# A change to a kernel

A Trainium2 kernel in raw Bass. Each change is traced through the code before it is run; then its result is given, and at the end why.

## The inputs

The reference program's inputs, by name, type and shape:

~~~text
dense_ctx: float32 [1024, 16]
ids: int32 [1024, 39]
tbl_0: float32 [12500, 16]
tbl_1: float32 [12500, 16]
tbl_2: float32 [125000, 16]
tbl_3: float32 [12500, 16]
tbl_4: float32 [1000, 16]
tbl_5: float32 [1250, 16]
tbl_6: float32 [1250, 16]
tbl_7: float32 [12500, 16]
tbl_8: float32 [1250, 16]
tbl_9: float32 [12500, 16]
tbl_10: float32 [125000, 16]
tbl_11: float32 [125000, 16]
tbl_12: float32 [12500, 16]
tbl_13: float32 [1000, 16]
tbl_14: float32 [125000, 16]
tbl_15: float32 [125000, 16]
tbl_16: float32 [125000, 16]
tbl_17: float32 [1000, 16]
tbl_18: float32 [125000, 16]
tbl_19: float32 [1250, 16]
tbl_20: float32 [1250, 16]
tbl_21: float32 [12500, 16]
tbl_22: float32 [1000, 16]
tbl_23: float32 [1000, 16]
tbl_24: float32 [1000, 16]
tbl_25: float32 [1000, 16]
tbl_26: float32 [12500, 16]
tbl_27: float32 [125000, 16]
tbl_28: float32 [1250, 16]
tbl_29: float32 [125000, 16]
tbl_30: float32 [1000, 16]
tbl_31: float32 [1250, 16]
tbl_32: float32 [1000, 16]
tbl_33: float32 [12500, 16]
tbl_34: float32 [12500, 16]
tbl_35: float32 [12500, 16]
tbl_36: float32 [1250, 16]
tbl_37: float32 [1250, 16]
tbl_38: float32 [125000, 16]
W_top1: float32 [400, 512]
b_top1: float32 [512]
W_top2: float32 [512, 256]
b_top2: float32 [256]
W_top3: float32 [256, 1]
L0_rec_f0: float32 [1521, 128]
L0_rec_f1: float32 [4992, 128]
L0_rec_f2: float32 [4992, 128]
~~~

## The kernel

This version passes the check below. Parts that the changes do not touch are left out, as marked.

~~~python
import concourse.bass as bass
from concourse import mybir
from contextlib import ExitStack
FP32 = mybir.dt.float32
F32R = mybir.dt.float32r
I32 = mybir.dt.int32
ALU = mybir.AluOpType
ACT = mybir.ActivationFunctionType
AX = mybir.AxisListType
B, F, D, H = 1024, 39, 16, 128
N1, N2, ND = 512, 256, 16
P = 128
BLK_B = P // D
TILE_B = 4 * BLK_B
QUADS = B // P
TILES, BLOCKS = 4, 16
COLS = 4 * P
REP = 3
FX = F + 1
KPART = REP * F
SHIFTS = F // 2 + 1
PAIRK = (SHIFTS + REP - 1) // REP
LAST_ROWS = (SHIFTS - REP * (PAIRK - 1)) * F
XT_ROWS = 2 * F
X_STEP = XT_ROWS
X_LOADS, WIDE_STORES, DIAG_LOADS = 1, 3, BLK_B
PIECES = 10
A_PIECES = [0, 2, 4, 6, 8]
D_PIECES = [1, 3, 5, 7, 9]
D_OPS = sum(min(4, F - 4 * q) for q in D_PIECES)
PARTS = 4 * len(A_PIECES)
WARM_UP = 14
TREE = 3
BANKS = 5
S_PAIR = [3 + 4 * k for k in range(PAIRK)]
S_HIGH = [x + 1 for x in S_PAIR]
S_LOW = [x + 2 for x in S_PAIR]
S_SUM = [x + 7 for x in S_PAIR]
S_G = [2, 12, 22, 32]
S_G_FIRST = [2, 12, 22, 38]
# ... lines 41 to 47 left out
S_Y = 55
G_LAG = 3
Q_HALVE, Q_FINISH = 7, 8
FIELDS = 4
GATHERS = (F + FIELDS - 1) // FIELDS
WIDE = F + 20
S_X = [14, 20, 30, 20]
def rows_of(k):
    return KPART if k < PAIRK - 1 else LAST_ROWS
def cin_kernel(nc, t, out):
    ctx = ExitStack()
    with ctx:
        def sb(name, shape, dt=FP32):
            return ctx.enter_context(nc.sbuf_tensor(name, shape, dt))
        def bank(name):
            return ctx.enter_context(nc.psum_tensor(name, [P, 512], FP32))
        def sem(name):
            return ctx.enter_context(nc.semaphore(name))
# ... lines 66 to 68 left out
        w1_hi = sb("w1_hi", [P, F * H], F32R)
        w1_lo = sb("w1_lo", [P, F * H], F32R)
        w2 = sb("w2", [P, F, H])
        wt1 = sb("wt1", [P, 4, N1])
        wt2 = sb("wt2", [P, N1 // P, N2])
        wt3 = sb("wt3", [P, N2 // P])
        bt1 = sb("bt1", [P, N1 // P])
        bt2 = sb("bt2", [P, N2 // P])
        dense = sb("dense", [P, B])
        ids = sb("ids", [P, B // TILE_B, GATHERS], I32)
        first_row = sb("first_row", [P, GATHERS], I32)
        rows = [sb(f"rows{i}", [P, GATHERS], I32) for i in range(2)]
        emb = [sb(f"emb{i}", [P, GATHERS, D]) for i in range(2)]
        x_cols = [sb(f"x_cols{i}", [P, 4, FX]) for i in range(TILES)]
        x_rep = [sb(f"x_rep{i}", [KPART, COLS]) for i in range(2)]
        partners = [sb(f"partners{i}", [KPART, PAIRK, COLS]) for i in range(2)]
        pairs = [sb(f"pairs{i}", [KPART, COLS]) for i in range(2)]
# ... lines 86 to 92 left out
        x_diag = [sb(f"x_diag{i}", [P, 4, BLK_B, FX]) for i in range(2)]
        G = sb("G", [P, TILES, FX, TILE_B])
# ... lines 95 to 99 left out
        pieces = [bank(f"pieces{i}") for i in range(BANKS)]
        xbank = bank("xbank")
        cur1_bank = bank("cur1_bank")
        gbank = bank("gbank")
        h_sums = [xbank[:, m * P:(m + 1) * P] for m in range(N1 // P)]
        h1_last = [pieces[m][:, 0:P] for m in range(N1 // P)]
        h2_last = [pieces[4][:, m * P:(m + 1) * P] for m in range(N2 // P)]
        w0_raw = partners[1][:, 0:2, :].rearrange("p j c -> p (j c)")[:, 0:PAIRK * H].rearrange(
            "p (k m) -> p k m", m=H)
        w0_swapped = partners[1][:, 2:4, :].rearrange("p j c -> p (j c)")[:, 0:PAIRK * H].rearrange(
            "p (k m) -> p k m", m=H)
        w1_raw = [(parts[i][:, 0:n, :], slice(i * PARTS * H, (i * PARTS + n) * H))
                  for i, n in ((0, PARTS), (1, F - PARTS))]
        shift_rows = G[0:F].rearrange("p t f b -> p (t f b)")[:, 0:PAIRK * KPART].rearrange(
            "p (k r) -> p k r", r=KPART)
        x_wide = t["x_wide"]
        const_loaded = sem("const_loaded")
        w0_loaded = sem("w0_loaded")
        w1_loaded = sem("w1_loaded")
        top_loaded = sem("top_loaded")
        ids_loaded = sem("ids_loaded")
        first_row_loaded = sem("first_row_loaded")
        zeros_set = sem("zeros_set")
        w0_summed = sem("w0_summed")
        w0_hi_ready = sem("w0_hi_ready")
        w0_lo_ready = sem("w0_lo_ready")
        w1_hi_ready = sem("w1_hi_ready")
        w1_lo_ready = sem("w1_lo_ready")
        gathered = [sem(f"gathered{i}") for i in range(2)]
        rows_ready = sem("rows_ready")
        ones_set = sem("ones_set")
        x_rep_loaded = [sem(f"x_rep_loaded{i}") for i in range(2)]
        transposed = sem("transposed")
        x_cols_ready = sem("x_cols_ready")
        first_partners = sem("first_partners")
        wide_stored = sem("wide_stored")
        partners_loaded = [sem(f"partners_loaded{i}") for i in range(2)]
        pairs_ready = sem("pairs_ready")
        pairs_hi_ready = sem("pairs_hi_ready")
        pairs_lo_ready = sem("pairs_lo_ready")
        pairs_used = sem("pairs_used")
        cur1_hi_ready = sem("cur1_hi_ready")
# ... lines 142 to 150 left out
        diag_cleared = sem("diag_cleared")
# ... lines 152 to 163 left out
        block = ctx.enter_context(nc.Block())
        def wait(eng, s, value):
            if not isinstance(value, int) or value > 0:
                eng.wait_ge(s, value)
        def value(eng, v):
            if not isinstance(v, int):
                eng.compute_val(v)
            return v
        def over_quads(eng, quad):
            for u in range(QUADS):
                quad(u, u == 0, u == QUADS - 1)
        @block.sync
        def _(sp):
            sp.dma_start(ids[:], t["ids"]).then_inc(ids_loaded, 16)
            sp.dma_start(first_row[:], t["first_row"]).then_inc(first_row_loaded, 16)
            for part, cols in w1_raw:
                sp.dma_start(part, t["w1"][cols, :].rearrange("(f g) m -> g f m", g=H)).then_inc(w1_loaded, 16)
            sp.dma_start(ident[:], t["ident"]).then_inc(const_loaded, 16)
            sp.dma_start(shift_rows, t["shift_rows"]).then_inc(const_loaded, 16)
            whole = KPART * (PAIRK - 1)
            sp.dma_start(w0_raw[:, 0:PAIRK - 1, :],
                         t["w0"][0:whole, :].rearrange("(k p) m -> p k m", p=KPART)).then_inc(w0_loaded, 16)
            sp.dma_start(w0_raw[0:LAST_ROWS, PAIRK - 1, :], t["w0"][whole:, :]).then_inc(w0_loaded, 16)
            sp.dma_start(w0_swapped[F:KPART, 0, :], t["w0_swapped"][0:KPART - F, :]).then_inc(w0_loaded, 16)
            sp.dma_start(w0_swapped[:, 1:PAIRK - 1, :], t["w0_swapped"][KPART - F:whole - F, :].rearrange(
                "(k p) m -> p k m", p=KPART)).then_inc(w0_loaded, 16)
            sp.dma_start(w0_swapped[0:LAST_ROWS, PAIRK - 1, :], t["w0_swapped"][whole - F:, :]
                         ).then_inc(w0_loaded, 16)
            def store_tile(tile, i):
                gathers = value(sp, (tile - i % 2) * GATHERS * 8 + GATHERS * 16)
                flat = x_wide[bass.ds(tile, 1), :, :]
                src = emb[i % 2]
                sp.wait_ge(gathered[i % 2], gathers)
                whole = bass.AP(flat.tensor, flat.offset, [[D, P], [FIELDS * COLS, GATHERS], [1, D]])
                sp.dma_start(whole, src[:]).then_inc(wide_stored, 16)
                some = bass.AP(flat.tensor, flat.offset + (F + 1) * COLS, [[D, (FIELDS - 1) * TILE_B], [1, D]])
                sp.dma_start(some, src[TILE_B:P, 0, :]).then_inc(wide_stored, 16)
                more = bass.AP(flat.tensor, flat.offset + (F + FIELDS) * COLS, [[D, P], [FIELDS * COLS, 4], [1, D]])
                sp.dma_start(more, src[:, 1:5, :]).then_inc(wide_stored, 16)
            def load_x(tile, i):
                stored = value(sp, (tile + 1) * WIDE_STORES * 16)
                used, turned = value(sp, (tile - 1) * PAIRK), value(sp, tile - 1)
                wait(sp, pairs_ready, used)
                wait(sp, x_cols_ready, turned)
                sp.wait_ge(wide_stored, stored)
                first = x_wide[bass.ds(tile, 1), 0:F, :].rearrange("o r c -> (o r) c")
                for r in range(REP):
                    sp.dma_start(x_rep[i % 2][r * F:(r + 1) * F, :], first).then_inc(x_rep_loaded[i % 2], 16)
            def load_partners(tile, i):
                for r in range(REP):
                    steps = len(range(r, SHIFTS, REP))
                    first = x_wide[bass.ds(tile, 1), r:r + F, :].rearrange("o r c -> (o r) c")
                    src = bass.AP(first.tensor, first.offset, [[COLS, F], [REP * COLS, steps], [1, COLS]])
                    sp.dma_start(partners[i % 2][r * F:(r + 1) * F, 0:steps, :], src
                                 ).then_inc(partners_loaded[i % 2], 16)
            def load_diag(tile, i):
                turned, used = value(sp, tile + 1), value(sp, (tile - 1) * 4)
                sp.wait_ge(x_cols_ready, turned)
                wait(sp, g_ready, used)
                for b in range(BLK_B):
                    at = slice(b * D, (b + 1) * D)
                    sp.dma_start(x_diag[i % 2][at, :, b, :], x_cols[i][at]).then_inc(x_diag_loaded[i % 2], 16)
            store_tile(0, 0)
            load_x(0, 0)
            sp.dma_start(w2[:], t["w2"].rearrange("(f g) m -> g f m", g=H)).then_inc(top_loaded, 16)
            sp.dma_start(wt1[:], t["wt1"].rearrange("(k p) n -> p k n", p=P)).then_inc(top_loaded, 16)
            sp.dma_start(wt2[:], t["wt2"].rearrange("(k p) n -> p k n", p=P)).then_inc(top_loaded, 16)
            sp.dma_start(wt3[:], t["wt3"]).then_inc(top_loaded, 16)
            sp.dma_start(bt1[:], t["bt1"]).then_inc(top_loaded, 16)
            sp.dma_start(bt2[:], t["bt2"]).then_inc(top_loaded, 16)
            sp.dma_start(dense[:], t["dense"]).then_inc(top_loaded, 16)
            store_tile(1, 1)
            load_x(1, 1)
            sp.wait_ge(w0_lo_ready, 1)
            load_partners(1, 1)
            sp.wait_ge(diag_cleared, 2)
            load_diag(0, 0)
            def quad(u, first, last):
                for i in range(TILES):
                    tile, ahead = u * TILES + i, not (last and i >= TILES - 2)
                    if ahead:
                        store_tile(tile + 2, (i + 2) % TILES)
                        load_x(tile + 2, (i + 2) % TILES)
                        load_partners(tile + 2, (i + 2) % TILES)
                    if not (last and i == TILES - 1):
                        load_diag(tile + 1, (i + 1) % TILES)
            over_quads(sp, quad)
            sp.wait_ge(y_copied, QUADS)
            sp.dma_start(out, y).then_inc(out_stored, 16)
            sp.wait_ge(out_stored, 16)
        @block.gpsimd
        def _(pool):
            def find_rows(tile, i):
                wait(pool, gathered[i % 2], value(pool, (tile - i % 2) * GATHERS * 8))
                wait(pool, wide_stored, value(pool, (tile - 1) * WIDE_STORES * 16))
                pool.tensor_tensor(rows[i % 2][:], ids[:, bass.ds(tile, 1), :].rearrange("p o j -> p (o j)"),
                                   first_row[:], ALU.add).then_inc(rows_ready, 1)
                pool.wait_ge(rows_ready, value(pool, tile + 1))
            def gather(tile, i, j):
                pool.indirect_dma_start(
                    emb[i % 2][:, j, :], None, t["table"],
                    bass.IndirectOffsetOnAxis(ap=rows[i % 2][:, j:j + 1], axis=0)).then_inc(gathered[i % 2], 16)
            def add_parts(u, n):
                g, v, out4 = u * BLOCKS + n, parts[n % 2], tails[n % 2]
                pool.wait_ge(prod_done, (g + 1) * len(A_PIECES))
                pool.wait_ge(acc_done, (g + 1) * D_OPS)
                pool.tensor_tensor(v[:, 0:8], v[:, 0:8], v[:, 8:16], ALU.add).then_inc(tree_done, 1)
                pool.wait_ge(tree_done, g * TREE + 1)
                pool.tensor_tensor(v[:, 0:4], v[:, 0:4], v[:, 4:8], ALU.add).then_inc(tree_done, 1)
                wait(pool, cur2_ready, g - 1)
                pool.wait_ge(tree_done, g * TREE + 2)
                pool.tensor_tensor(out4[:], v[:, 0:4], v[:, 16:20], ALU.add).then_inc(tree_done, 1)
            pool.wait_ge(ids_loaded, 16)
            pool.wait_ge(first_row_loaded, 16)
            for tile in range(2):
                find_rows(tile, tile)
                for j in range(GATHERS):
                    gather(tile, tile, j)
                if tile == 0:
                    for i in range(2):
                        pool.memset(x_diag[i][:], 0.0).then_inc(diag_cleared, 1)
                    for i in range(TILES):
                        pool.memset(x_cols[i][:, :, F:FX], 1.0).then_inc(ones_set, 1)
            find_rows(2, 2)
            for j in range(GATHERS):
                gather(2, 2, j)
            find_rows(3, 3)
            def quad(u, first, last):
                for n in range(BLOCKS):
                    i, k = n // 4, n % 4
                    tile = u * TILES + i + 3
                    if not (last and i >= 1):
                        for j in range(GATHERS * k // 4, GATHERS * (k + 1) // 4):
                            gather(tile, i + 3, j)
                    if k == 3 and not last:
                        find_rows(tile + 1, i + 4)
                    if not (last and n == BLOCKS - 1):
                        add_parts(u, n)
            over_quads(pool, quad)
        @block.scalar
        def _(act):
            def weigh_piece(u, n, q):
                g, i = u * BLOCKS + n, A_PIECES.index(q)
                k = g * len(A_PIECES) + i
                if i == 0:
                    wait(act, tree_done, (g - 1) * TREE)
                    act.wait_ge(x_cols_ready, u * TILES + n // 4 + 1)
                act.wait_ge(l2a_ready, k + 1)
                src = pieces[(n * PIECES + q) % BANKS]
                for r in range(4):
# ... lines 314 to 317 left out
            def copy_x_cols(tile, i):
                act.wait_ge(transposed, tile + 1)
                wait(act, acc_done, (tile - 3) * 4 * D_OPS)
                if i >= 2:
                    wait(act, x_diag_loaded[i % 2], (tile - i) // 2 * 16 * DIAG_LOADS)
                else:
                    wait(act, x_diag_loaded[i % 2], (tile - i - 2) // 2 * 16 * DIAG_LOADS)
                src = xbank[:, 0:4 * X_STEP].rearrange("p (j f) -> p j f", f=X_STEP)
                nc.scalar.activation(x_cols[i][:, :, 0:F], src[:, :, 0:F], ACT.Copy).then_inc(x_cols_ready, 1)
            def take_pairs_high(tile, i, k):
                g, buf, rows = tile * PAIRK + k, (i * PAIRK + k) % 2, rows_of(k)
                act.wait_ge(pairs_ready, g + 1)
                wait(act, pairs_used, g - 1)
                nc.scalar.activation(pairs_hi[buf][0:rows, :], pairs[buf][0:rows, :], ACT.Copy
                                     ).then_inc(pairs_hi_ready, 1)
            def copy_cur1_hi(tile, i):
                act.wait_ge(pairs_used, (tile + 1) * PAIRK)
                wait(act, l2d_ready, (tile - 1) * 4 * len(D_PIECES))
                nc.scalar.activation(cur1_hi[i % 2][:], cur1_bank[:], ACT.Copy).then_inc(cur1_hi_ready, 1)
            def copy_g(u, n):
                g = u * BLOCKS + n
                act.wait_ge(g_ready, g + 1)
                if n == 0:
                    wait(act, l3_copied, u)
                dst = G[:, n // 4, :, (n % 4) * BLK_B:(n % 4 + 1) * BLK_B]
                nc.scalar.activation(dst, gbank[:, 0:FX * BLK_B].rearrange("p (b f) -> p f b", f=FX),
                                     ACT.Copy).then_inc(g_copied, 1)
            def copy_l3(u):
                act.wait_ge(l3_ready, u + 1)
                wait(act, y_ready, u)
                nc.scalar.activation(sum2.rearrange("p (t b) -> p t b", b=TILE_B), G[:, :, F, :], ACT.Copy)
                nc.scalar.activation(sum3, xbank[:, 0:P], ACT.Copy).then_inc(l3_copied, 1)
            def relu1(u, half, sums=h_sums):
                act.wait_ge(top_loaded, 7 * 16)
                act.wait_ge(h1_ready, u + 1)
                wait(act, h2_ready, u)
                for m in range(half * N1 // P // 2, (half + 1) * N1 // P // 2):
                    last = nc.scalar.activation(h1[:, m, :], sums[m], ACT.Relu,
                                                bias=bt1[:, m:m + 1])
                last.then_inc(h1_copied, 1)
            def relu2(u, sums=h_sums):
                act.wait_ge(h2_ready, u + 1)
                act.wait_ge(h1_ready, u + 1)
                for m in range(N2 // P):
                    last = nc.scalar.activation(h2[:, m, :], sums[m], ACT.Relu,
                                                bias=bt2[:, m:m + 1])
                last.then_inc(h2_copied, 1)
            def copy_y(u):
                act.wait_ge(y_ready, u + 1)
                nc.scalar.activation(sum1[0:1, bass.ds(u * P, P)], xbank[0:1, 0:P], ACT.Copy).then_inc(y_copied, 1)
            act.wait_ge(w1_loaded, 2 * 16)
            for part, cols in w1_raw:
                last = nc.scalar.activation(w1_hi[:, cols], part.rearrange("p f m -> p (f m)"), ACT.Copy)
            last.then_inc(w1_hi_ready, 1)
            act.wait_ge(w0_summed, 1)
            nc.scalar.activation(w0_hi[:, 0:PAIRK - 1, :], w0_raw[:, 0:PAIRK - 1, :], ACT.Copy)
            nc.scalar.activation(w0_hi[0:LAST_ROWS, PAIRK - 1, :], w0_raw[0:LAST_ROWS, PAIRK - 1, :], ACT.Copy
                                 ).then_inc(w0_hi_ready, 1)
            act.wait_ge(ones_set, TILES)
            copy_x_cols(0, 0)
            for k in range(PAIRK):
                take_pairs_high(0, 0, k)
            copy_cur1_hi(0, 0)
            act.wait_ge(w1_lo_ready, 1)
            def quad(u, first, last):
                for i in range(TILES):
                    tile, more = u * TILES + i, not (last and i == TILES - 1)
                    for s in range(4 * PIECES):
                        n, q = 4 * i + s // PIECES, s % PIECES
                        if q in A_PIECES:
                            weigh_piece(u, n, q)
                        if more and s in S_HIGH:
                            take_pairs_high(tile + 1, i + 1, S_HIGH.index(s))
                        if more and s == S_X[i] + 1:
                            copy_x_cols(tile + 1, (i + 1) % TILES)
                        if s - 1 in (S_G_FIRST if i == 0 else S_G):
                            if n >= G_LAG:
                                copy_g(u, n - G_LAG)
                            elif not first:
                                copy_g(u - 1, BLOCKS + n - G_LAG)
                        at = 4 * PIECES * i + s
                        if not first:
                            if at == S_L3_COPY:
                                copy_l3(u - 1)
                            if at in S_RELU1:
                                relu1(u - 1, S_RELU1.index(at))
                            if at == S_RELU2:
                                relu2(u - 1)
                            if at - 1 == S_Y:
                                copy_y(u - 1)
                        if more and s == S_SUM[-1] + 1:
                            copy_cur1_hi(tile + 1, i + 1)
# ... lines 410 to 419 left out
        def _(dve):
            def sum_piece(u, n, q):
                g, i = u * BLOCKS + n, D_PIECES.index(q)
                if i == 0:
                    dve.wait_ge(prod_done, g * len(A_PIECES) + 1)
                dve.wait_ge(l2d_ready, g * len(D_PIECES) + i + 1)
                src = pieces[(n * PIECES + q) % BANKS]
                for r in range(min(4, F - 4 * q)):
                    f, e = 4 * q + r, 4 * i + r
                    acc = parts[n % 2][:, r, :]
                    if i > 0 and r % 2 == 0:
                        dve.wait_ge(acc_done, g * D_OPS + min(e - 2, D_OPS))
                    nc.vector.scalar_tensor_tensor(acc, src[:, r * H:(r + 1) * H], x_cols[n // 4][:, n % 4, f:f + 1],
                                                   acc, ALU.mult, ALU.add).then_inc(acc_done, 1)
            def make_pairs(tile, i, k):
                g, buf, rows = tile * PAIRK + k, (i * PAIRK + k) % 2, rows_of(k)
                if k == 0:
                    dve.wait_ge(x_rep_loaded[i % 2], (tile - i % 2) * 8 * REP + 16 * REP)
                    dve.wait_ge(partners_loaded[i % 2], (tile - i % 2) * 8 * REP + i % 2 * 16 * REP)
                wait(dve, pairs_lo_ready, g - 1)
                nc.vector.tensor_tensor(pairs[buf][0:rows, :], partners[i % 2][0:rows, k, :], x_rep[i % 2][0:rows, :],
                                        ALU.mult).then_inc(pairs_ready, 1)
            def make_first_pairs(k):
                rows = rows_of(k)
                dve.wait_ge(x_rep_loaded[0], 16 * REP)
                dve.wait_ge(first_partners, k + 1)
                wait(dve, pairs_lo_ready, k - 1)
                nc.vector.tensor_tensor(pairs[k % 2][0:rows, :], pieces[k % BANKS][0:rows, :], x_rep[0][0:rows, :],
                                        ALU.mult).then_inc(pairs_ready, 1)
            def take_pairs_low(tile, i, k):
                g, buf, rows = tile * PAIRK + k, (i * PAIRK + k) % 2, rows_of(k)
                dve.wait_ge(pairs_hi_ready, g + 1)
                wait(dve, pairs_used, g - 1)
                nc.vector.tensor_tensor(pairs_lo[buf][0:rows, :], pairs[buf][0:rows, :],
                                        pairs_hi[buf][0:rows, :].bitcast(FP32), ALU.subtract
                                        ).then_inc(pairs_lo_ready, 1)
            def take_cur1(tile, col, i):
                dve.wait_ge(cur1_hi_ready, tile + 1)
                nc.vector.tensor_tensor(cur1_lo[i % 2][:], cur1_bank[:], cur1_hi[i % 2][:].bitcast(FP32),
                                        ALU.subtract).then_inc(cur1_lo_ready, 1)
                nc.vector.tensor_reduce(sum1[:, bass.ds(col, TILE_B)],
                                        cur1_bank[:].rearrange("p (b d) -> p b d", d=D), AX.X, ALU.add
                                        ).then_inc(sum1_ready, 1)
            def add_last_parts():
                g, v, out4 = QUADS * BLOCKS - 1, parts[(BLOCKS - 1) % 2], tails[(BLOCKS - 1) % 2]
                dve.wait_ge(prod_done, (g + 1) * len(A_PIECES))
                dve.wait_ge(acc_done, (g + 1) * D_OPS)
                nc.vector.tensor_tensor(v[:, 0:8], v[:, 0:8], v[:, 8:16], ALU.add).then_inc(tree_done, 1)
                dve.wait_ge(tree_done, g * TREE + 1)
                nc.vector.tensor_tensor(v[:, 0:4], v[:, 0:4], v[:, 4:8], ALU.add).then_inc(tree_done, 1)
                dve.wait_ge(cur2_ready, g - 1)
                dve.wait_ge(tree_done, g * TREE + 2)
                nc.vector.tensor_tensor(out4[:], v[:, 0:4], v[:, 16:20], ALU.add).then_inc(tree_done, 1)
            def halve_tails(u, n):
                g, v = u * BLOCKS + n, tails[n % 2]
                dve.wait_ge(tree_done, (g + 1) * TREE)
                nc.vector.tensor_tensor(v[:, 0:2], v[:, 0:2], v[:, 2:4], ALU.add).then_inc(halved, 1)
            def finish_cur2(u, n):
                g, v = u * BLOCKS + n, tails[n % 2]
                wait(dve, g_ready, g - 1)
                dve.wait_ge(halved, g + 1)
                nc.vector.tensor_tensor(cur2[n % 2][:], v[:, 0], v[:, 1], ALU.add).then_inc(cur2_ready, 1)
            nc.vector.memset(w0_swapped[0:F, 0, :], 0.0).then_inc(zeros_set, 1)
            dve.wait_ge(w0_loaded, 5 * 16)
            dve.wait_ge(zeros_set, 1)
            for rows, ks in ((KPART, slice(0, PAIRK - 1)), (LAST_ROWS, slice(PAIRK - 1, PAIRK))):
                last = nc.vector.tensor_tensor(w0_raw[0:rows, ks, :], w0_raw[0:rows, ks, :], w0_swapped[0:rows, ks, :],
                                               ALU.add)
            last.then_inc(w0_summed, 1)
            dve.wait_ge(w0_hi_ready, 1)
            for rows, ks in ((KPART, slice(0, PAIRK - 1)), (LAST_ROWS, slice(PAIRK - 1, PAIRK))):
                last = nc.vector.tensor_tensor(w0_lo[0:rows, ks, :], w0_raw[0:rows, ks, :],
                                               w0_hi[0:rows, ks, :].bitcast(FP32), ALU.subtract)
            last.then_inc(w0_lo_ready, 1)
            dve.wait_ge(w1_hi_ready, 1)
            for part, cols in w1_raw:
                last = nc.vector.tensor_tensor(w1_lo[:, cols], part.rearrange("p f m -> p (f m)"),
                                               w1_hi[:, cols].bitcast(FP32), ALU.subtract)
            last.then_inc(w1_lo_ready, 1)
            make_first_pairs(0)
            for k in range(1, PAIRK):
                make_first_pairs(k)
                take_pairs_low(0, 0, k - 1)
            take_pairs_low(0, 0, PAIRK - 1)
            take_cur1(0, 0, 0)
            def quad(u, first, last):
                for i in range(TILES):
                    tile, more = u * TILES + i, not (last and i == TILES - 1)
                    for s in range(4 * PIECES):
                        n, q = 4 * i + s // PIECES, s % PIECES
                        if q in D_PIECES:
                            sum_piece(u, n, q)
                        if q in (Q_HALVE, Q_FINISH):
                            step = halve_tails if q == Q_HALVE else finish_cur2
                            if n >= 2:
                                step(u, n - 2)
                            elif not first:
                                step(u - 1, BLOCKS + n - 2)
                        if more and s in S_PAIR:
                            make_pairs(tile + 1, i + 1, S_PAIR.index(s))
                        if more and s in S_LOW:
                            take_pairs_low(tile + 1, i + 1, S_LOW.index(s))
                        if more and s == S_SUM[-1] + 2:
                            take_cur1(tile + 1, (tile + 1) * TILE_B, i + 1)
# ... lines 524 to 530 left out
        def _(pe):
            def transpose_x(tile, i, first=True):
                pe.wait_ge(x_rep_loaded[i % 2], (tile - i % 2) * 8 * REP + 16 * REP)
                wait(pe, x_cols_ready, tile)
                if i == 2 and not first:
                    pe.wait_ge(y_copied, (tile - i) // TILES)
                for j in range(4):
                    last = nc.tensor.transpose(xbank[:, j * X_STEP:(j + 1) * X_STEP],
                                               x_rep[i % 2][0:XT_ROWS, j * P:(j + 1) * P], ident[0:XT_ROWS, 0:XT_ROWS])
                last.then_inc(transposed, 1)
            def shift_first(k):
                if k == 0:
                    pe.wait_ge(x_rep_loaded[0], 16 * REP)
                wait(pe, pairs_ready, k - BANKS + 1)
                nc.tensor.matmul(pieces[k % BANKS][0:rows_of(k), :], shift_rows[:, k, 0:rows_of(k)], x_rep[0][0:F, :],
                                 start=True, stop=True).then_inc(first_partners, 1)
            def sum_pairs(tile, i, k):
                g, buf, rows = tile * PAIRK + k, (i * PAIRK + k) % 2, rows_of(k)
                pe.wait_ge(pairs_lo_ready, g + 1)
                if k == 0:
                    wait(pe, cur1_lo_ready, tile)
                    wait(pe, sum1_ready, tile)
                hi, lo = pairs_hi[buf][0:rows, :], pairs_lo[buf][0:rows, :]
                nc.tensor.matmul(cur1_bank[:], w0_hi[0:rows, k, :], hi, start=k == 0, stop=False)
                nc.tensor.matmul(cur1_bank[:], w0_lo[0:rows, k, :], hi, start=False, stop=False)
                nc.tensor.matmul(cur1_bank[:], w0_hi[0:rows, k, :], lo, start=False, stop=k == PAIRK - 1
                                 ).then_inc(pairs_used, 1)
            def layer2_piece(u, n, q):
# ... lines 559 to 561 left out
                if back in D_PIECES:
                    wait(pe, acc_done, g * D_OPS + min(4 * (D_PIECES.index(back) + 1), D_OPS))
                else:
                    wait(pe, prod_done, g * len(A_PIECES) + A_PIECES.index(back) + 1)
                lo, hi = cur1_lo[n // 4 % 2], cur1_hi[n // 4 % 2]
                cols = slice(n % 4 * P, (n % 4 + 1) * P)
# ... lines 568 to 572 left out
            def make_g(u, n):
                g = u * BLOCKS + n
                pe.wait_ge(cur2_ready, g + 1)
                if n % 4 == 0:
                    tile = u * TILES + n // 4
                    pe.wait_ge(x_diag_loaded[n // 4 % 2], (tile - n // 4 % 2) * 8 * DIAG_LOADS + 16 * DIAG_LOADS)
                wait(pe, g_copied, g)
                nc.tensor.matmul(gbank[:, 0:FX * BLK_B], cur2[n % 2][:], x_diag[n // 4 % 2][:, n % 4].rearrange("p b f -> p (b f)"),
                                 start=True, stop=True).then_inc(g_ready, 1)
            def layer3(u, step, tiles):
                if step == 0:
                    pe.wait_ge(top_loaded, 7 * 16)
                    pe.wait_ge(g_copied, (u + 1) * BLOCKS)
                    pe.wait_ge(x_cols_ready, tiles)
                for f in range(step * L3_STEP, (step + 1) * L3_STEP):
                    last = nc.tensor.matmul(xbank[:, 0:P], w2[:, f, :], G[:, :, f, :], start=f == 0, stop=f == F - 1)
                if step == F // L3_STEP - 1:
                    last.then_inc(l3_ready, 1)
            def top1_early(u, m, sums):
                dst, ms = sums[m], slice(m * P, (m + 1) * P)
                if m == 0:
                    pe.wait_ge(sum1_ready, (u + 1) * TILES)
                nc.tensor.matmul(dst, wt1[:, 0, ms], sum1[:, bass.ds(u * P, P)], start=True, stop=False)
                nc.tensor.matmul(dst, wt1[:, 3, ms], dense[:, bass.ds(u * P, P)], start=False, stop=False)
            def top1_late(u, m, sums):
                dst, ms = sums[m], slice(m * P, (m + 1) * P)
                nc.tensor.matmul(dst, wt1[:, 1, ms], sum2, start=False, stop=False)
                last = nc.tensor.matmul(dst, wt1[:, 2, ms], sum3, start=False, stop=True)
                if m == N1 // P - 1:
                    last.then_inc(h1_ready, 1)
            def top2(u, m, sums=h_sums):
                pe.wait_ge(h1_copied, (u + 1) * 2)
                for k in range(N1 // P):
                    last = nc.tensor.matmul(sums[m], wt2[:, k, m * P:(m + 1) * P], h1[:, k, :],
                                            start=k == 0, stop=k == N1 // P - 1)
                if m == N2 // P - 1:
                    last.then_inc(h2_ready, 1)
            def top3(u):
                pe.wait_ge(h2_copied, u + 1)
                for k in range(N2 // P):
                    last = nc.tensor.matmul(xbank[0:1, 0:P], wt3[:, k:k + 1], h2[:, k, :], start=k == 0,
                                            stop=k == N2 // P - 1)
                last.then_inc(y_ready, 1)
            def warm_up(count, bank):
                for _ in range(count):
                    nc.tensor.matmul(bank[:], w1_hi[:, 0:P], w1_hi[:, 0:512], start=True, stop=True)
            pe.wait_ge(w1_hi_ready, 1)
            pe.wait_ge(gathered[0], GATHERS * 16)
            warm_up(WARM_UP, pieces[0])
            pe.wait_ge(const_loaded, 2 * 16)
            ahead = BANKS
            for k in range(ahead):
                shift_first(k)
                if k == 1:
                    transpose_x(0, 0)
            pe.wait_ge(w0_hi_ready, 1)
            pe.wait_ge(w0_lo_ready, 1)
            for k in range(PAIRK):
                sum_pairs(0, 0, k)
                if k + ahead < PAIRK:
                    shift_first(k + ahead)
            warm_up(6, pieces[4])
            pe.wait_ge(w1_hi_ready, 1)
            pe.wait_ge(w1_lo_ready, 1)
            def quad(u, first, last):
                for i in range(TILES):
                    tile, more = u * TILES + i, not (last and i == TILES - 1)
                    pe.wait_ge(cur1_hi_ready, tile + 1)
                    pe.wait_ge(cur1_lo_ready, tile + 1)
                    for s in range(4 * PIECES):
                        n, q = 4 * i + s // PIECES, s % PIECES
                        layer2_piece(u, n, q)
                        if more and s == S_X[i]:
                            transpose_x(tile + 1, (i + 1) % TILES, first)
                        if more and s in S_SUM:
                            sum_pairs(tile + 1, i + 1, S_SUM.index(s))
                        if s in (S_G_FIRST if i == 0 else S_G):
                            if n >= G_LAG:
                                make_g(u, n - G_LAG)
                            elif not first:
                                make_g(u - 1, BLOCKS + n - G_LAG)
                        at = 4 * PIECES * i + s
                        if not first:
                            if at in S_L3:
                                layer3(u - 1, S_L3.index(at), u * TILES + 2)
                            if at in S_H1:
                                if at == S_H1[0]:
                                    pe.wait_ge(l3_copied, u)
                                top1_early(u - 1, S_H1.index(at), h_sums)
                                top1_late(u - 1, S_H1.index(at), h_sums)
                            if at in S_H2:
                                top2(u - 1, S_H2.index(at))
                            if at == S_Y:
                                top3(u - 1)
            over_quads(pe, quad)
            u = QUADS - 1
            pe.wait_ge(cur1_lo_ready, QUADS * TILES)
            pe.wait_ge(sum1_ready, QUADS * TILES)
            warm_up(4, cur1_bank)
            make_g(u, BLOCKS - 3)
            warm_up(4, cur1_bank)
            make_g(u, BLOCKS - 2)
            pe.wait_ge(acc_done, QUADS * BLOCKS * D_OPS)
            pe.wait_ge(prod_done, QUADS * BLOCKS * len(A_PIECES))
            for m in range(N1 // P):
                top1_early(u, m, h1_last)
# ... lines 679 to 688 left out
def kernel(**inputs):
# ... lines 690 to 694 left out
    rows = np.concatenate([i * F + (i + s) % F for s in range(SHIFTS)])
# ... lines 696 to 700 left out
    ids = by_field.reshape(B // TILE_B, TILE_B, GATHERS, FIELDS).transpose(3, 1, 0, 2).reshape(P, B // TILE_B, GATHERS)
    first_row = np.repeat(begins[field].reshape(GATHERS, FIELDS).T, TILE_B, axis=0)
    wt1 = np.zeros((4 * P, N1), np.float32)
    wt1[0:3 * P + ND] = np.asarray(inputs["W_top1"])
    dense = np.zeros((P, B), np.float32)
    dense[0:ND] = np.asarray(inputs["dense_ctx"]).T
    k, row = np.arange(PAIRK)[:, None], np.arange(KPART)[None, :]
    source = (row % F + REP * k + row // F) % F
    shift_rows = (np.arange(F)[:, None, None] == source).astype(np.float32)
    def by_partition(v):
        return np.ascontiguousarray(np.asarray(v).reshape(-1, P).T)
    arrays = {
        "ids": np.ascontiguousarray(ids), "first_row": np.ascontiguousarray(first_row),
        "w0": w0[rows], "w0_swapped": w0[swapped],
        "w1": np.asarray(inputs["L0_rec_f1"]), "w2": np.asarray(inputs["L0_rec_f2"]),
        "wt1": wt1, "bt1": by_partition(inputs["b_top1"]),
        "wt2": np.asarray(inputs["W_top2"]), "bt2": by_partition(inputs["b_top2"]),
        "wt3": by_partition(inputs["W_top3"]),
# ... lines 719 to 723 left out
    t = {k: nc.dram_tensor(f"in_{k}", v.shape, mybir.dt.from_np(v.dtype), kind="ExternalInput").ap()
         for k, v in arrays.items()}
    t["x_wide"] = nc.dram_tensor("x_wide", (B // TILE_B, WIDE, COLS), FP32, kind="Internal").ap()
    out = nc.dram_tensor("out", (1, B), FP32, kind="ExternalOutput").ap()
# ... lines 728 to 731 left out
~~~

## The check

Each version is built for the chip and then run in the instruction-level simulator with its race detector on. The run must end, and the outputs must be finite and agree with the reference within bounds. A version can fail by a data race, a semaphore race, a deadlock, NaN or inf, wrong values, a read of memory that it has not written, or a refusal by the build. The simulator fills memory that was never written with NaN and refuses most reads of bytes that still belong to an earlier tile.

## Change 1, to the kernel above

~~~diff
--- before.py
+++ after.py
@@ -23,7 +23,7 @@
 LAST_ROWS = (SHIFTS - REP * (PAIRK - 1)) * F
 XT_ROWS = 2 * F
 X_STEP = XT_ROWS
-X_LOADS, WIDE_STORES, DIAG_LOADS = 1, 3, BLK_B
+X_LOADS, WIDE_STORES, DIAG_LOADS = 1, 2, BLK_B
 PIECES = 10
 A_PIECES = [0, 2, 4, 6, 8]
 D_PIECES = [1, 3, 5, 7, 9]
@@ -110,12 +110,13 @@
             "p (k m) -> p k m", m=H)
         w1_raw = [(parts[i][:, 0:n, :], slice(i * PARTS * H, (i * PARTS + n) * H))
                   for i, n in ((0, PARTS), (1, F - PARTS))]
-        shift_rows = G[0:F].rearrange("p t f b -> p (t f b)")[:, 0:PAIRK * KPART].rearrange(
+        shift_rows = G[0:KPART].rearrange("p t f b -> p (t f b)")[:, 0:PAIRK * KPART].rearrange(
             "p (k r) -> p k r", r=KPART)
+        first_banks = pieces + [gbank]
         x_wide = t["x_wide"]
         const_loaded = sem("const_loaded")
         w0_loaded = sem("w0_loaded")
-        w1_loaded = sem("w1_loaded")
+        w1_loaded = [sem(f"w1_loaded{i}") for i in range(2)]
         top_loaded = sem("top_loaded")
         ids_loaded = sem("ids_loaded")
         first_row_loaded = sem("first_row_loaded")
@@ -132,6 +133,7 @@
         transposed = sem("transposed")
         x_cols_ready = sem("x_cols_ready")
         first_partners = sem("first_partners")
+        rows_stored = sem("rows_stored")
         wide_stored = sem("wide_stored")
         partners_loaded = [sem(f"partners_loaded{i}") for i in range(2)]
         pairs_ready = sem("pairs_ready")
@@ -176,10 +178,7 @@
         def _(sp):
             sp.dma_start(ids[:], t["ids"]).then_inc(ids_loaded, 16)
             sp.dma_start(first_row[:], t["first_row"]).then_inc(first_row_loaded, 16)
-            for part, cols in w1_raw:
-                sp.dma_start(part, t["w1"][cols, :].rearrange("(f g) m -> g f m", g=H)).then_inc(w1_loaded, 16)
             sp.dma_start(ident[:], t["ident"]).then_inc(const_loaded, 16)
-            sp.dma_start(shift_rows, t["shift_rows"]).then_inc(const_loaded, 16)
             whole = KPART * (PAIRK - 1)
             sp.dma_start(w0_raw[:, 0:PAIRK - 1, :],
                          t["w0"][0:whole, :].rearrange("(k p) m -> p k m", p=KPART)).then_inc(w0_loaded, 16)
@@ -189,26 +188,28 @@
                 "(k p) m -> p k m", p=KPART)).then_inc(w0_loaded, 16)
             sp.dma_start(w0_swapped[0:LAST_ROWS, PAIRK - 1, :], t["w0_swapped"][whole - F:, :]
                          ).then_inc(w0_loaded, 16)
+            for (part, cols), loaded in zip(w1_raw, w1_loaded):
+                sp.dma_start(part, t["w1"][cols, :].rearrange("(f g) m -> g f m", g=H)).then_inc(loaded, 16)
+            sp.dma_start(shift_rows, t["shift_rows"]).then_inc(const_loaded, 16)
             def store_tile(tile, i):
                 gathers = value(sp, (tile - i % 2) * GATHERS * 8 + GATHERS * 16)
                 flat = x_wide[bass.ds(tile, 1), :, :]
                 src = emb[i % 2]
                 sp.wait_ge(gathered[i % 2], gathers)
                 whole = bass.AP(flat.tensor, flat.offset, [[D, P], [FIELDS * COLS, GATHERS], [1, D]])
-                sp.dma_start(whole, src[:]).then_inc(wide_stored, 16)
+                sp.dma_start(whole, src[:]).then_inc(rows_stored, 16)
                 some = bass.AP(flat.tensor, flat.offset + (F + 1) * COLS, [[D, (FIELDS - 1) * TILE_B], [1, D]])
                 sp.dma_start(some, src[TILE_B:P, 0, :]).then_inc(wide_stored, 16)
                 more = bass.AP(flat.tensor, flat.offset + (F + FIELDS) * COLS, [[D, P], [FIELDS * COLS, 4], [1, D]])
                 sp.dma_start(more, src[:, 1:5, :]).then_inc(wide_stored, 16)
             def load_x(tile, i):
-                stored = value(sp, (tile + 1) * WIDE_STORES * 16)
-                used, turned = value(sp, (tile - 1) * PAIRK), value(sp, tile - 1)
-                wait(sp, pairs_ready, used)
-                wait(sp, x_cols_ready, turned)
-                sp.wait_ge(wide_stored, stored)
+                wait(sp, pairs_ready, (tile - 1) * PAIRK)
+                wait(sp, x_cols_ready, tile - 1)
+                sp.wait_ge(rows_stored, (tile + 1) * 16)
                 first = x_wide[bass.ds(tile, 1), 0:F, :].rearrange("o r c -> (o r) c")
                 for r in range(REP):
                     sp.dma_start(x_rep[i % 2][r * F:(r + 1) * F, :], first).then_inc(x_rep_loaded[i % 2], 16)
+                sp.wait_ge(wide_stored, (tile + 1) * WIDE_STORES * 16)
             def load_partners(tile, i):
                 for r in range(REP):
                     steps = len(range(r, SHIFTS, REP))
@@ -225,13 +226,6 @@
                     sp.dma_start(x_diag[i % 2][at, :, b, :], x_cols[i][at]).then_inc(x_diag_loaded[i % 2], 16)
             store_tile(0, 0)
             load_x(0, 0)
-            sp.dma_start(w2[:], t["w2"].rearrange("(f g) m -> g f m", g=H)).then_inc(top_loaded, 16)
-            sp.dma_start(wt1[:], t["wt1"].rearrange("(k p) n -> p k n", p=P)).then_inc(top_loaded, 16)
-            sp.dma_start(wt2[:], t["wt2"].rearrange("(k p) n -> p k n", p=P)).then_inc(top_loaded, 16)
-            sp.dma_start(wt3[:], t["wt3"]).then_inc(top_loaded, 16)
-            sp.dma_start(bt1[:], t["bt1"]).then_inc(top_loaded, 16)
-            sp.dma_start(bt2[:], t["bt2"]).then_inc(top_loaded, 16)
-            sp.dma_start(dense[:], t["dense"]).then_inc(top_loaded, 16)
             store_tile(1, 1)
             load_x(1, 1)
             sp.wait_ge(w0_lo_ready, 1)
@@ -247,6 +241,16 @@
                         load_partners(tile + 2, (i + 2) % TILES)
                     if not (last and i == TILES - 1):
                         load_diag(tile + 1, (i + 1) % TILES)
+                    if first and i == 0:
+                        load_top()
+            def load_top():
+                sp.dma_start(w2[:], t["w2"].rearrange("(f g) m -> g f m", g=H)).then_inc(top_loaded, 16)
+                sp.dma_start(wt1[:], t["wt1"].rearrange("(k p) n -> p k n", p=P)).then_inc(top_loaded, 16)
+                sp.dma_start(wt2[:], t["wt2"].rearrange("(k p) n -> p k n", p=P)).then_inc(top_loaded, 16)
+                sp.dma_start(wt3[:], t["wt3"]).then_inc(top_loaded, 16)
+                sp.dma_start(bt1[:], t["bt1"]).then_inc(top_loaded, 16)
+                sp.dma_start(bt2[:], t["bt2"]).then_inc(top_loaded, 16)
+                sp.dma_start(dense[:], t["dense"]).then_inc(top_loaded, 16)
             over_quads(sp, quad)
             sp.wait_ge(y_copied, QUADS)
             sp.dma_start(out, y).then_inc(out_stored, 16)
@@ -255,7 +259,8 @@
         def _(pool):
             def find_rows(tile, i):
                 wait(pool, gathered[i % 2], value(pool, (tile - i % 2) * GATHERS * 8))
-                wait(pool, wide_stored, value(pool, (tile - 1) * WIDE_STORES * 16))
+                wait(pool, rows_stored, (tile - 1) * 16)
+                wait(pool, wide_stored, (tile - 1) * WIDE_STORES * 16)
                 pool.tensor_tensor(rows[i % 2][:], ids[:, bass.ds(tile, 1), :].rearrange("p o j -> p (o j)"),
                                    first_row[:], ALU.add).then_inc(rows_ready, 1)
                 pool.wait_ge(rows_ready, value(pool, tile + 1))
@@ -273,17 +278,16 @@
                 wait(pool, cur2_ready, g - 1)
                 pool.wait_ge(tree_done, g * TREE + 2)
                 pool.tensor_tensor(out4[:], v[:, 0:4], v[:, 16:20], ALU.add).then_inc(tree_done, 1)
+            for i in range(TILES):
+                pool.memset(x_cols[i][:, :, F:FX], 1.0).then_inc(ones_set, 1)
             pool.wait_ge(ids_loaded, 16)
             pool.wait_ge(first_row_loaded, 16)
             for tile in range(2):
                 find_rows(tile, tile)
                 for j in range(GATHERS):
                     gather(tile, tile, j)
-                if tile == 0:
-                    for i in range(2):
-                        pool.memset(x_diag[i][:], 0.0).then_inc(diag_cleared, 1)
-                    for i in range(TILES):
-                        pool.memset(x_cols[i][:, :, F:FX], 1.0).then_inc(ones_set, 1)
+            for i in range(2):
+                pool.memset(x_diag[i][:], 0.0).then_inc(diag_cleared, 1)
             find_rows(2, 2)
             for j in range(GATHERS):
                 gather(2, 2, j)
@@ -365,20 +369,20 @@
             def copy_y(u):
                 act.wait_ge(y_ready, u + 1)
                 nc.scalar.activation(sum1[0:1, bass.ds(u * P, P)], xbank[0:1, 0:P], ACT.Copy).then_inc(y_copied, 1)
-            act.wait_ge(w1_loaded, 2 * 16)
-            for part, cols in w1_raw:
-                last = nc.scalar.activation(w1_hi[:, cols], part.rearrange("p f m -> p (f m)"), ACT.Copy)
-            last.then_inc(w1_hi_ready, 1)
             act.wait_ge(w0_summed, 1)
             nc.scalar.activation(w0_hi[:, 0:PAIRK - 1, :], w0_raw[:, 0:PAIRK - 1, :], ACT.Copy)
             nc.scalar.activation(w0_hi[0:LAST_ROWS, PAIRK - 1, :], w0_raw[0:LAST_ROWS, PAIRK - 1, :], ACT.Copy
                                  ).then_inc(w0_hi_ready, 1)
+            for (part, cols), loaded in zip(w1_raw, w1_loaded):
+                act.wait_ge(loaded, 16)
+                nc.scalar.activation(w1_hi[:, cols], part.rearrange("p f m -> p (f m)"), ACT.Copy
+                                     ).then_inc(w1_hi_ready, 1)
             act.wait_ge(ones_set, TILES)
             copy_x_cols(0, 0)
             for k in range(PAIRK):
                 take_pairs_high(0, 0, k)
             copy_cur1_hi(0, 0)
-            act.wait_ge(w1_lo_ready, 1)
+            act.wait_ge(w1_lo_ready, 2)
             def quad(u, first, last):
                 for i in range(TILES):
                     tile, more = u * TILES + i, not (last and i == TILES - 1)
@@ -444,7 +448,8 @@
                 dve.wait_ge(x_rep_loaded[0], 16 * REP)
                 dve.wait_ge(first_partners, k + 1)
                 wait(dve, pairs_lo_ready, k - 1)
-                nc.vector.tensor_tensor(pairs[k % 2][0:rows, :], pieces[k % BANKS][0:rows, :], x_rep[0][0:rows, :],
+                nc.vector.tensor_tensor(pairs[k % 2][0:rows, :], first_banks[k % len(first_banks)][0:rows, :],
+                                        x_rep[0][0:rows, :],
                                         ALU.mult).then_inc(pairs_ready, 1)
             def take_pairs_low(tile, i, k):
                 g, buf, rows = tile * PAIRK + k, (i * PAIRK + k) % 2, rows_of(k)
@@ -491,11 +496,10 @@
                 last = nc.vector.tensor_tensor(w0_lo[0:rows, ks, :], w0_raw[0:rows, ks, :],
                                                w0_hi[0:rows, ks, :].bitcast(FP32), ALU.subtract)
             last.then_inc(w0_lo_ready, 1)
-            dve.wait_ge(w1_hi_ready, 1)
-            for part, cols in w1_raw:
-                last = nc.vector.tensor_tensor(w1_lo[:, cols], part.rearrange("p f m -> p (f m)"),
-                                               w1_hi[:, cols].bitcast(FP32), ALU.subtract)
-            last.then_inc(w1_lo_ready, 1)
+            for n, (part, cols) in enumerate(w1_raw):
+                dve.wait_ge(w1_hi_ready, n + 1)
+                nc.vector.tensor_tensor(w1_lo[:, cols], part.rearrange("p f m -> p (f m)"),
+                                        w1_hi[:, cols].bitcast(FP32), ALU.subtract).then_inc(w1_lo_ready, 1)
             make_first_pairs(0)
             for k in range(1, PAIRK):
                 make_first_pairs(k)
@@ -541,9 +545,9 @@
             def shift_first(k):
                 if k == 0:
                     pe.wait_ge(x_rep_loaded[0], 16 * REP)
-                wait(pe, pairs_ready, k - BANKS + 1)
-                nc.tensor.matmul(pieces[k % BANKS][0:rows_of(k), :], shift_rows[:, k, 0:rows_of(k)], x_rep[0][0:F, :],
-                                 start=True, stop=True).then_inc(first_partners, 1)
+                wait(pe, pairs_ready, k - len(first_banks) + 1)
+                nc.tensor.matmul(first_banks[k % len(first_banks)][0:rows_of(k), :], shift_rows[:, k, 0:rows_of(k)],
+                                 x_rep[0][:], start=True, stop=True).then_inc(first_partners, 1)
             def sum_pairs(tile, i, k):
                 g, buf, rows = tile * PAIRK + k, (i * PAIRK + k) % 2, rows_of(k)
                 pe.wait_ge(pairs_lo_ready, g + 1)
@@ -620,8 +624,7 @@
             pe.wait_ge(gathered[0], GATHERS * 16)
             warm_up(WARM_UP, pieces[0])
             pe.wait_ge(const_loaded, 2 * 16)
-            ahead = BANKS
-            for k in range(ahead):
+            for k in range(PAIRK):
                 shift_first(k)
                 if k == 1:
                     transpose_x(0, 0)
@@ -629,11 +632,9 @@
             pe.wait_ge(w0_lo_ready, 1)
             for k in range(PAIRK):
                 sum_pairs(0, 0, k)
-                if k + ahead < PAIRK:
-                    shift_first(k + ahead)
+            pe.wait_ge(w1_hi_ready, 2)
+            pe.wait_ge(w1_lo_ready, 2)
             warm_up(6, pieces[4])
-            pe.wait_ge(w1_hi_ready, 1)
-            pe.wait_ge(w1_lo_ready, 1)
             def quad(u, first, last):
                 for i in range(TILES):
                     tile, more = u * TILES + i, not (last and i == TILES - 1)
@@ -706,7 +707,8 @@
     dense[0:ND] = np.asarray(inputs["dense_ctx"]).T
     k, row = np.arange(PAIRK)[:, None], np.arange(KPART)[None, :]
     source = (row % F + REP * k + row // F) % F
-    shift_rows = (np.arange(F)[:, None, None] == source).astype(np.float32)
+    shift_rows = np.zeros((KPART, PAIRK, KPART), np.float32)
+    shift_rows[0:F] = np.arange(F)[:, None, None] == source
     def by_partition(v):
         return np.ascontiguousarray(np.asarray(v).reshape(-1, P).T)
     arrays = {
~~~

### Trace

1. The hunks in order.
- Constants: `WIDE_STORES` 3 to 2.
- `shift_rows` becomes a view of `G[0:KPART]`; `first_banks = pieces + [gbank]`, six banks; `w1_loaded` becomes two semaphores.
- New semaphore `rows_stored`.
- SP: the w1 and `shift_rows` loads move behind the w0 loads.
- `store_tile`: the `whole` store increments `rows_stored`. `load_x` waits on it and takes the `wide_stored` wait to its end.
- The seven top loads move into `load_top`, in quad 0 after i = 0.
- Pool: `find_rows` waits on both store semaphores; the x_cols memsets go first, the x_diag memsets after the tile 1 gathers.
- ACT: w0_hi before w1_hi; one w1_hi increment per part; `w1_lo_ready` wait 2.
- DVE: first pairs read `first_banks`; w1_lo per part.
- PE: `shift_first` over six banks and 117 input rows, all seven before `sum_pairs`; the waits for 2 come before `warm_up(6, ...)`.
- Host: `shift_rows` padded with zeros to (117, 7, 117).

2. Constants. SHIFTS = 20, PAIRK = 22 // 3 = 7, KPART = 117, LAST_ROWS = (20 - 18) * 39 = 78, GATHERS = 10. A G row holds 4 * 40 * 32 = 5120 elements, and the view uses 7 * 117 = 819. The DMA shapes (117, 7, 117) agree. No SBUF tensor is added, and the semaphores grow by two.

3. Can G be overwritten while shift_rows is in use? G's printed writer is `copy_g`, which waits `g_ready` from `make_g`, issued by PE after every `shift_first`. The Trainium skill on TensorE says that matmuls start and complete in program order, so g_ready implies that the shifts have finished reading. Closed there.

4. New operand `x_rep[0][:]` has 117 rows, with stationary `shift_rows[:, k, 0:rows]` of 117 rows. Are rows 39 to 116 written? `load_x` writes [0:39], [39:78] and [78:117], and PE waits `x_rep_loaded[0]` 48, all three. Weight rows 39 and up come as zeros from `np.zeros`, multiplied by finite data, so the product is unchanged. Output is 117 or 78 rows by 512 fp32, one bank.

5. Bank reuse. k = 0..4 goes to pieces 0..4, k = 5 to gbank, k = 6 to pieces[0]. `wait(pe, pairs_ready, k - 6 + 1)` is 0 at k = 5 and 1 at k = 6, so pieces[0] is rewritten only after `make_first_pairs(0)` has read it. DVE uses the same index expression. While PE writes pieces[0], DVE may read pieces[1]: another bank. Does `make_g(0, 0)` hit gbank under a DVE read? PE has by then passed `pairs_lo_ready` 7, which follows `pairs_hi_ready` and `pairs_ready` 7, so all first pairs are read. The same chain covers `warm_up(6, pieces[4])` and the first layer2 banks, whatever the unprinted lines of layer2_piece wait for.

6. Could issuing seven shifts before any sum deadlock? Shift 6 needs pairs_ready 1. DVE gives that after w1_lo, `x_rep_loaded[0]` and first_partners 1. Nothing there needs pairs_used. `make_first_pairs(2)` needs pairs_lo_ready 1, hence pairs_hi_ready 1; ACT reaches `take_pairs_high(0, 0, 0)` after `transposed` 1, issued at k == 1. ACT at k = 2 needs pairs_used 1, from PE's sum 0, reachable once shift 6 has gone. The chain has no cycle.

7. Start of the chain: SP issues all early loads without waits. DVE waits w0_loaded 80 (five DMAs), increments w0_summed; ACT makes w0_hi; DVE makes w0_lo. ACT then waits `loaded` 16 for each part and increments w1_hi_ready to 1, then 2. DVE waits n + 1. PE's first warm-up reads `w1_hi[:, 0:512]`; part 0 covers columns 0 to 2559, so value 1 suffices. ACT writes from 2560 on meanwhile, disjoint bytes. One semaphore per w1 DMA avoids partial counts being mistaken.

8. w1_raw lives in `parts`. Who may write parts before w1_lo is done? ACT waits `w1_lo_ready` 2 before the quads; DVE produces it in its own order; and its `sum_piece` also waits prod_done. Pool waits prod_done. PE waits hi 2 and lo 2 before layer 2. The removed `dve.wait_ge(w1_hi_ready, 1)` is replaced inside the loop.

9. Split stores. `whole` writes 10 groups of 4 fields, rows 0 to 39 of x_wide (128 * 16 = 4 * 512 elements each). `some` writes rows 40 to 42, `more` rows 43 to 58. `load_x` reads rows 0 to 38, only `whole`. Tile 0 waits rows_stored 16, tile 1 32, last tile (tile + 1) * 16. Could tile 1's store fill tile 0's count? `store_tile(1, 1)` is issued after `load_x(0, 0)` has waited rows_stored 16 and wide_stored 32, so one tile's stores are in flight at a time. The two wide DMAs share a semaphore, but only the full sum is awaited.

10. `load_partners` reads rows up to 19 + 38 = 57 and follows `load_x`, whose closing wait gives (tile + 1) * 32. Tile 1: 64; rows_stored 32 too. Both are satisfied by issued DMAs.

11. Reuse of emb: `find_rows(2, 2)` waits rows_stored 16 and wide_stored 32, tile 0's three stores, before its gathers write emb[0]. `find_rows(3, 3)` waits 32 and 64. All three emb reads remain covered.

12. The dropped `value(sp, ...)` calls: u comes from Python `range`, so tile is an int and `value` only returned it. `wait` skips non-positive values, as at tile 0. x_rep[0] is overwritten for tile 2 after pairs_ready 7 and x_cols_ready 1, which imply that all seven shifts and the transposes finished.

13. Pool memsets: x_cols' ones column is set first, and ACT waits ones_set 4. x_diag clears before `find_rows(2, 2)`; SP waits diag_cleared 2 before `load_diag(0, 0)`. The clears need only `find_rows` 0 and 1, which carry no positive store or gathered waits.

14. `load_top` is defined before `over_quads(sp, quad)` runs, so the name resolves. It issues seven DMAs, total 112. Consumers: `layer3` step 0 and `relu1` wait 112, both for u - 1 from quad 1 on; `top1_early` for u = 0 follows `l3_copied`, which follows layer3. SP reaches the load after load_diag(1, 1), which needs x_cols_ready 2, made in quad 0. No consumer in quad 0 holds that up.

15. Left-out lines: the bodies of layer2_piece, weigh_piece, the aliases of sum2 and sum3, and the tail. Nothing printed ties them to the changed names.

16. Weighing: no fault was found. The riskiest new access is the use of gbank for shift 5, closed by PE's `pairs_lo_ready` wait in `sum_pairs` before any `make_g`; next is the early x_rep load, closed by the disjoint rows of the stores and `rows_stored`. The forecast is that the version will pass.

Verdict before the run: it passes the check (chance of passing: 90 in 100).

### Result

The version passed the check. It also gave the right result on a Trainium2 chip.

## Why change 1 passed

A near version failed with a semaphore race:

~~~text
SemaphoreRace: SP (I-73) increments semaphore 123:wide_stored from 32 to 48 and is not ordered after Pool (I-910)'s wait for it >= 32, which can be met by SP (I-65) (incremented it to 16), SP (I-66) (incremented it to 32) and also by SP (I-66) (incremented it to 32) and this update: on hardware the wait may pass after either.
~~~

From that version to this one:

~~~diff
--- before.py
+++ after.py
@@ -210,6 +210,6 @@
                 for r in range(REP):
                     sp.dma_start(x_rep[i % 2][r * F:(r + 1) * F, :], first).then_inc(x_rep_loaded[i % 2], 16)
+                sp.wait_ge(wide_stored, (tile + 1) * WIDE_STORES * 16)
             def load_partners(tile, i):
-                sp.wait_ge(wide_stored, (tile + 1) * WIDE_STORES * 16)
                 for r in range(REP):
                     steps = len(range(r, SHIFTS, REP))
~~~

The easiest place to break was the shared count `wide_stored`. Each tile adds 32 to it from two DMAs. Pool's `find_rows(2, 2)` waits for 32 before tile 2's gathers overwrite `emb[0]`, which tile 0's `some` and `more` stores read. The count proves those reads finished only if tile 1's stores are issued after the full 32. The last line of `load_x`, `sp.wait_ge(wide_stored, (tile + 1) * WIDE_STORES * 16)`, ensures it: SP runs `load_x(0, 0)` before `store_tile(1, 1)`.

The near version has that line in `load_partners`. Tile 0 never calls it, since its partners come from `shift_first`, so SP reaches `store_tile(1, 1)` with only `rows_stored` waited. The message shows Pool's wait for >= 32 and an unordered SP increment from 32 to 48. These are likely `find_rows(2, 2)` and tile 1's `some` store. The deciding rule, from the message and the line that was moved, is that an increment which a wait does not count but which could help meet it must be ordered after the wait, or be held back until the earlier increments that the wait counts are complete. The Trainium skill on DMA gives the chip's reason: a DMA's engines finish independently, so two DMAs in flight on one semaphore can fill a count early. No run shown here observed corrupted `emb[0]` data in the near version.

The trace in hindsight. The forecast was right. Step 9 decided it: it asked whether tile 1's store could fill tile 0's count and closed that with `load_x(0, 0)` having waited `rows_stored` 16 and `wide_stored` 32. Step 11 tied the same counts to the reuse of `emb`. The last step named gbank and the early `x_rep` load as riskiest and left out this shared semaphore, though step 9 had closed it. Step 15 set the left-out bodies aside without guessing. The simulator pass and the correct chip result settle that doubt for the runs made.

To carry over. When a wait on a semaphore shared by several DMAs is moved, check that every tile, the specially handled first one included, still waits for its full count before the next tile's DMAs on that semaphore are issued, or that those DMAs are ordered after every wait that needs that count.
